# A change to a kernel

A Trainium2 kernel in Tile. Each change is traced through the code before it is run; then its result is given, and at the end why.

## The inputs

From the reference program:

~~~python
kernel_name = 'mk_cond_resid_d1_seqx_r2_855ae6'
def setup_inputs(seed: int=0):
    np.random.seed(seed)
    _w = jnp.asarray
    def _rec_inputs():
        import jax
        import jax.numpy as jnp
        _rk = jax.random.key(seed)
        x = -0.000125 + 0.9999 * jax.random.normal(jax.random.fold_in(_rk, 1), (8, 512, 1024), jnp.float32)
        _lenS = 512 - jax.random.randint(jax.random.fold_in(_rk, 7), (8,), 0, max(1, 512 // 4) + 1, jnp.int32)
        _lenS2 = 512 - jax.random.randint(jax.random.fold_in(_rk, 8), (8,), 0, max(1, 512 // 4) + 1, jnp.int32)
        cond_2048 = 7.82532e-05 + 0.0100527 * jax.random.normal(jax.random.fold_in(_rk, 11), (8, 1024), jnp.float32)
        return (x, cond_2048)
    x, cond_2048 = _rec_inputs()
    def _L0_cond_setup():
        import jax, jax.numpy as jnp
        import numpy as np
        NUM_BLOCKS = 8
        NUM_LAYERS = 4
        EPS = 1e-06
        key = jax.random.key(seed)
        ks = jax.random.split(key, 6)
        B, S, H = (4, 2048, 1024)
        inputs = jax.random.normal(ks[0], (B, S, H), dtype=jnp.float32)
        query_vectors = jax.random.normal(ks[1], (NUM_LAYERS, H), dtype=jnp.float32) * 0.01
        lim = float(np.sqrt(6.0 / (H + H)))
        Wk = jax.random.uniform(ks[2], (H, H), minval=-lim, maxval=lim, dtype=jnp.float32)
        Wo = jax.random.uniform(ks[3], (H, H), minval=-lim, maxval=lim, dtype=jnp.float32)
        rms_weight = jnp.ones((H,), dtype=jnp.float32)
        ln_gamma = jnp.ones((H,), dtype=jnp.float32)
        ln_beta = jnp.zeros((H,), dtype=jnp.float32)
        return {'inputs': inputs, 'layer_idx': 1, 'rms_weight': rms_weight, 'query_vectors': query_vectors, 'Wk': Wk, 'Wo': Wo, 'ln_gamma': ln_gamma, 'ln_beta': ln_beta}
    _L0_cond_all = _L0_cond_setup()
    _L0_cond_in = {k: v for k, v in _L0_cond_all.items() if k in ('rms_weight', 'Wk', 'Wo', 'ln_gamma', 'ln_beta')}
    del _L0_cond_all
    return {'x': x, 'cond_2048': cond_2048, 'L0_cond_rms_weight': _L0_cond_in['rms_weight'], 'L0_cond_Wk': _L0_cond_in['Wk'], 'L0_cond_Wo': _L0_cond_in['Wo'], 'L0_cond_ln_gamma': _L0_cond_in['ln_gamma'], 'L0_cond_ln_beta': _L0_cond_in['ln_beta']}
~~~

## The kernel

This version passes the check below. Parts that the changes do not touch are left out, as marked.

~~~python
from contextlib import ExitStack
import concourse.bass as bass
import concourse.tile as tile
from concourse import mybir
from concourse._compat import with_exitstack
F32 = mybir.dt.float32
BF16 = mybir.dt.bfloat16
AF = mybir.ActivationFunctionType
ALU = mybir.AluOpType
AX = mybir.AxisListType
P = 128
EPS = 1e-6
BIG = 1e30
LAYER = 1
NBLK = 8
GROUPS=(2,2,2,2)
SLOTS = {"x": 14, "A": 2, "big": 3, "s": 2, "lt": 2, "pr": 1, "tab": 2, "blkT": 1,
         "bss": 1, "sm": 1, "sk": 1, "sum": 8, }
KINDS = "AAAAAAAA" + "A" * 24
UNITS=[[(1,"P"),(1,"P"),(2,"P")],[(2,"P"),(2,"P")],[(2,"P"),(2,"P")],[(2,"P"),(1,"P"),(1,"P")]]
LAT = 0.15
EARLY = 0.3
ATT = (1000, 44, 60, 76)
PITCH = 2.45
class Buf:
    def __init__(self, fam, shape, dtype, name, turn=None):
        self.fam, self.shape, self.dtype, self.name, self.turn = fam, shape, dtype, name, turn
        self.users, self.slot, self.t = [], None, None
class Step:
    def __init__(self, name, eng, dur, fn, after, bufs, early, tail):
        self.name, self.eng, self.dur, self.fn = name, eng, dur, fn
        self.after, self.bufs, self.early, self.tail = list(after), list(bufs), early, tail
        self.next, self.due, self.start, self.end, self.fix, self.cap = [], 1e9, None, None, None, 1e9
class Plan:
    def __init__(self, slots):
        self.steps, self.slots = [], dict(slots)
    def add(self, name, eng, dur, fn, after=(), bufs=(), early=0.0, tail=0.0):
        s = Step(name, eng, dur, fn, [a for a in after if a is not None], bufs, early, tail)
        for a in s.after:
            a.next.append(s)
        for b in s.bufs:
            b.users.append(s)
        self.steps.append(s)
        return s
    def order(self):
# ... lines 46 to 48 left out
        rank = {s: min(s.due - s.dur, s.cap) if s.fix is None else s.fix for s in self.steps}
        waiting = {s: len(s.after) for s in self.steps}
        free = {e: 0.0 for e in ("PE", "ACT", "DVE", "POOL", "SP")}
        room = {f: list(range(n)) for f, n in self.slots.items()}
        left = {}
        ready = [s for s in self.steps if not waiting[s]]
        at = {s: 0.0 for s in ready}
        running, done, now = [], [], 0.0
# ... lines 57 to 60 left out
        def fits(s):
            need = {}
            for b in s.bufs:
                if b.slot is None:
                    need[b.fam] = need.get(b.fam, 0) + 1
                    if b.turn is not None and b.turn > min(turns[b.fam]):
                        return False
            return all(len(room[f]) >= n for f, n in need.items())
        while len(done) < len(self.steps):
# ... lines 70 to 76 left out
            while moved:
                moved = False
                for e in free:
# ... lines 80 to 101 left out
                    for n in s.next:
                        waiting[n] -= 1
                        lag = 0.05 if n.eng == e and e != "SP" else LAT + s.tail
                        at[n] = max(at.get(n, 0.0), s.end + lag)
                        if not waiting[n]:
                            ready.append(n)
            later = [t for t in free.values() if t > now + 1e-9] + [at[s] for s in ready if at[s] > now + 1e-9]
# ... lines 109 to 126 left out
):
    nc = tc.nc
    B, S, H = x.shape
    HC = H // P
    QU = H // 4
    HF = QU // 2
    RT = 2
    VEC = 2
    assert sum(GROUPS) == B
    const = ctx.enter_context(tc.tile_pool(name="const", bufs=1))
    flow = ctx.enter_context(tc.tile_pool(name="flow", bufs=1))
    ps = ctx.enter_context(tc.tile_pool(name="ps", bufs=1, space=bass.MemoryType.PSUM))
    ctx.enter_context(tc.manual_schedule())
    plan = Plan(SLOTS)
    def flat(t):
        return t.rearrange("p a b -> p (a b)")
    def buf(fam, shape, name, dtype=F32, turn=None):
        return Buf(fam, shape, dtype, name, turn)
    def T(b):
        if b.t is None:
            pool = ps if b.fam in ("big", "s") else flow
            b.t = pool.tile(b.shape, b.dtype, tag=f"{b.fam}_{b.slot}", name=b.name)
        return b.t
    def fixed(shape, name, dtype=F32):
        return const.tile(shape, dtype, tag=name, name=name)
    xf = x.rearrange("b s h -> (b s) h")
    of = out.rearrange("b s h -> (b s) h")
    groups, at = [], 0
    for n, g in enumerate(GROUPS):
        lo, hi = at * S, (at + g) * S
# ... lines 157 to 162 left out
    sizes = sorted(set(GROUPS))
    GR, BR = 30, 31
    ident = fixed([P, P], "ident")
    diag4 = fixed([P, 32], "diag4")
    gbq = fixed([P, QU], "gbq")
    qw = fixed([P, QU], "qw")
    gam = fixed([P, H], "gam")
    junk = fixed([P, H], "junk", BF16)
    eps_t = fixed([P, 1], "eps_t")
    half_t = fixed([P, 4 * RT], "half_t")
    b_gq = Buf("tab", [P, QU], F32, "gamq")
    own = fixed([P, groups[0]["g"]], "own")
    xs = fixed([P, groups[0]["rows"], 2], "xs")
    pst = fixed([P, 2], "pst")
    bnt = fixed([P, 2, 6], "bnt")
    junkd = fixed([P, H], "junkd", BF16)
    pickgb = fixed([P, 2, P], "pickgb") if 4 in sizes else None
    b_v = Buf("A", [P, 4, QU], F32, "wq")
    b_w = Buf("A", [P, 6, P], F32, "wide")
    wq = lambda i: T(b_v)[:, i, :]
    blk = {g: fixed([P, 32], f"blk{g}") for g in sizes}
    b_s = Buf("A", [P, 4, P], F32, "spread")
    band = {g: fixed([P, P], f"band{g}") for g in sizes}
    pick = {g: fixed([P, 2, P], f"pick{g}") for g in sizes}
    far = {g: fixed([P, 32], f"far{g}") for g in sizes}
    stat = {n: [fixed([P, RT, 2, 32], f"stat{n}_{i}") for i in range(2)] for n in sorted({min(n, 1) * G["g"] for n, G in enumerate(groups)})}
    wkT = fixed([P, HC, H], "wkT")
    woT = fixed([P, HC, H], "woT")
    pool = nc.gpsimd
    def keep(v, pattern, base, mult, op=ALU.is_ge, fill=0.0):
        pool.affine_select(out=v, in_=v, pattern=pattern, compare_op=op, fill=fill, base=base, channel_multiplier=mult)
    def within(v, steps, base, width, fill=0.0):
        keep(v, steps, base, 1, fill=fill)
        keep(v, [[-s, n] for s, n in steps], width - 1 - base, -1, fill=fill)
    def spots(v, pattern, base, fill=1.0):
        keep(v, pattern, base, 1, ALU.not_equal, fill)
    def c_first():
        pool.memset(T(b_v), 0.0)
        pool.memset(gbq, 0.0)
        pool.memset(ident, 0.0)
        spots(ident, [[-1, P]], 0)
    def c_blk(g):
        pool.memset(blk[g], 1.0)
        within(blk[g], [[-16 // g, 32]], 0, 16 // g)
    def c_small():
        pool.memset(eps_t, EPS)
        pool.memset(half_t, -0.5)
        pool.memset(diag4, 0.0)
        for j in range(4):
            spots(diag4, [[-1, 32]], -32 * j)
        pool.memset(T(b_w), 0.0)
        for i, base in ((4, 0), (5, -GR)):
            spots(T(b_w)[:, i, :].rearrange("p (j m) -> p j m", j=4), [[-32, 4], [0, 32]], base)
        spots(T(b_w)[:, 0:4, :], [[-32, 4], [0, P]], -GR)
    def c_far(g):
        pool.memset(far[g], 0.0)
        for j in range(4):
            lo = far[g][32 * j : 32 * j + 32, : NBLK * g].rearrange("p (b n) -> p b n", n=NBLK)
            within(lo, [[-8, g], [0, NBLK]], 0, 8, fill=-BIG)
    def c_spread(g):
        pool.memset(T(b_s), 1.0)
        within(T(b_s).rearrange("p j (m i) -> p j m i", m=g), [[-32, 4], [-8, g], [0, P // g]], 0, 8)
    def c_band(g):
        pool.memset(band[g], 0.0)
        for h in range(2):
            lo = band[g][32 * h : 32 * h + 32].rearrange("p (m i) -> p m i", m=g)
            spots(lo, [[-1, g], [0, P // g]], -VEC)
    def c_pick(g):
        pool.memset(pick[g], 0.0)
        for k in range(2):
            v = pick[g][:, k, :].rearrange("p (r i m) -> p r i m", r=2, i=2)
            u = v[:, :, :, VEC : VEC + g]
            pool.memset(u, 1.0)
            within(u, [[0, 2], [-64, 2], [-8, g]], -32 * k, 8)
            if g == 4:
                pool.memset(pickgb[:, k, :], 0.0)
                v = pickgb[:, k, :].rearrange("p (r i m) -> p r i m", r=2, i=2)
            spots(v[:, :, :, 0:1], [[0, 2], [-64, 2], [0, 1]], -32 * k - GR, fill=-1.0 / H)
            spots(v[:, :, :, 1:2], [[0, 2], [-64, 2], [0, 1]], -32 * k - BR)
    def c_stat(g):
        if not g:
            n = groups[0]["g"]
            pool.memset(own, 1.0)
            within(own, [[-(P // n), n]], 0, P // n)
        for t in stat[g]:
            pool.memset(t, 0.0)
            pool.memset(t[:, :, :, 1:2], 1.0)
            if not g:
                continue
            v = t[:, :, :, VEC : VEC + g]
            pool.memset(v, -1.0)
            within(v, [[0, RT], [0, 2], [-(P // g), g]], 0, P // g)
    first = plan.add("c_first", "POOL", 1.0, c_first, bufs=[b_v])
    c_b = {g: plan.add(f"c_blk{g}", "POOL", 0.5, lambda g=g: c_blk(g)) for g in sizes}
    small = plan.add("c_small", "POOL", 3.0, c_small, bufs=[b_w])
    c_f = {g: plan.add(f"c_far{g}", "POOL", 1.5, lambda g=g: c_far(g)) for g in sizes}
    c_p = {g: plan.add(f"c_pick{g}", "POOL", 1.5, lambda g=g: c_pick(g)) for g in sizes}
    c_sp = {g: plan.add(f"c_spread{g}", "POOL", 2.0, lambda g=g: c_spread(g), bufs=[b_s]) for g in sizes[:1]}
    c_bd = {g: plan.add(f"c_band{g}", "POOL", 0.6, lambda g=g: c_band(g)) for g in sizes}
    c_st = {g: plan.add(f"c_stat{g}", "POOL", 1.2, lambda g=g: c_stat(g)) for g in stat}
    def quarters(v):
        return v.rearrange("(j k) -> j k", j=4)
    def rows(t, k):
        return t.rearrange("(j m) c -> m j c", m=32)[k]
    def load_vectors():
        nc.scalar.dma_start(out=rows(wq(0), 0), in_=quarters(cond[LAYER]))
        nc.scalar.dma_start(out=rows(wq(1), 0), in_=quarters(rms_w))
        nc.scalar.dma_start(out=rows(gbq, GR), in_=quarters(gamma))
        nc.scalar.dma_start(out=rows(gbq, BR), in_=quarters(beta))
        nc.scalar.preload_act_table_set("natural_log_exp_and_others")
    vec = plan.add("vec", "ACT", 3.0, load_vectors, [first], [b_v], tail=2.0)
    rate = 2.45
    stage, xt = {}, {}
    loads = [("w", 0, 0)] + [("x", 0, t) for t in range(groups[0]["rows"] // RT)] + [("w", 0, s) for s in (1, 2, 3)] + [("w", 1, s) for s in range(4)]
    loads += [("x", G["n"], t) for G in groups[1:] for t in range(G["rows"] // RT)]
    prev = None
    for kind, n, t in loads:
        b = buf("x", [P, RT, H], f"{kind}{n}_{t}")
        if kind == "w":
            src = (wk, wo)[n].rearrange("(q r f p) h -> f q p r h", q=2, r=2, f=2, p=P)[t // 2, t % 2]
# ... lines 283 to 295 left out
    def spread_gamma():
        for j in range(4):
            nc.tensor.matmul(T(b_g)[:, j, :], T(b_w)[:, j, :], gbq, start=True, stop=True)
    s = plan.add("pgam", "PE", 2.6, spread_gamma, [vec, small], [b_g, b_w])
    gam_ok = plan.add("gam", "ACT", 1.05, lambda: nc.scalar.copy(gam, flat(T(b_g))), [s], [b_g])
    b_h = buf("s", [P, QU], "pgq")
    s = plan.add("pgq", "PE", 0.7, lambda: nc.tensor.matmul(T(b_h), T(b_w)[:, 5, :], gbq, start=True, stop=True), [vec, small], [b_h, b_w])
    s = plan.add("gamq", "ACT", 0.4, lambda: nc.scalar.copy(T(b_gq), T(b_h)), [s], [b_h, b_gq])
    def gamq_ends():
        for j in range(4):
            keep(T(b_gq)[32 * j : 32 * j + 32, :], [[0, QU]], GR - 1, -1, fill=1.0)
    gamq_ok = plan.add("gamq1", "POOL", 1.6, gamq_ends, [s], [b_gq])
    turned = {}
    def turn(which, s):
        sb, ld = stage[which, s]
        wT = (wkT, woT)[which].rearrange("p c (q f k) -> p c q f k", q=4, f=2)
        parts = []
        for h4 in range(2):
            pt = buf("big", [P, 4, RT * P], f"pt{which}_{s}_{h4}")
            def go(h4=h4, pt=pt):
                for c in range(4):
                    for r in range(RT):
                        nc.tensor.transpose(
                            T(pt)[:, c, r * P : (r + 1) * P], T(sb)[:, r, bass.ts(4 * h4 + c, P)], ident
                        )
            def evac(h4=h4, pt=pt):
                dst = wT[:, 4 * h4 : 4 * h4 + 4, 2 * (s % 2) : 2 * (s % 2) + 2, s // 2, :]
                src = T(pt).rearrange("p c (r k) -> p c r k", r=RT)
                (nc.scalar.copy if h4 == 0 else nc.vector.tensor_copy)(dst, src)
            a = plan.add(f"tr{which}_{s}_{h4}", "PE", 1.04, go, [ld, first], [sb, pt])
            parts.append(plan.add(
                f"ev{which}_{s}_{h4}", ("ACT", "DVE")[h4], (1.0, 1.2)[h4], evac, [a], [pt]
            ))
        turned[which, s] = parts
# ... lines 330 to 334 left out
    def attention(G):
        n, g, early = G["n"], G["g"], 2.0
        NB = NBLK * g
        def add(*a, **k):
            st = plan.add(*a, early=EARLY, **k)
            st.cap = ATT[n]
            return st
        bs = buf("s", [P, QU], f"bs{n}")
        nt = G["rows"] // RT
        last = groups[n - 1]["pc_ok"] if n else None
        for t in range(nt):
            xb, ld = xt[n, t]
            def sums(t=t, xb=xb):
                for r in range(RT):
                    for j in range(4):
                        nc.tensor.matmul(
                            T(bs)[32 * j : 32 * j + 32, :], blk[g], T(xb)[:, r, bass.ts(j, QU)],
                            start=(t == 0 and r == 0), stop=(t == nt - 1 and r == RT - 1),
                        )
            last = add(f"bs{n}_{t}", "PE", 1.0, sums, [ld, c_b[g], last], [bs, xb])
        bss = buf("bss", [P, QU], f"bss{n}")
        a = add(f"bss{n}", "ACT", 0.4, lambda: nc.scalar.copy(T(bss), T(bs)), [last], [bs, bss])
        pblk = buf("s", [P, 2, P], f"pblk{n}")
        def to_columns():
            for c in range(2):
                nc.tensor.transpose(T(pblk)[:, c, :], T(bss)[:, bass.ts(c, P)], ident)
        a = add(f"pblk{n}", "PE", 0.42, to_columns, [a, first], [pblk, bss])
        blkT = buf("blkT", [P, 2, 4, 32], f"blkT{n}")
# ... lines 363 to 365 left out
        )
        def product(dst, wT, qs, lo, hi, cs=(0, HC)):
            for c in range(*cs):
                for j in qs:
                    nc.tensor.matmul(
                        dst[32 * j : 32 * j + 32, lo:hi], T(blkT)[:, c % 2, c // 2, :],
                        wT[:, c, j * QU + lo : j * QU + hi], start=(c == 0), stop=(c == HC - 1),
                    )
        keys = buf("s", [P, QU], f"keys{n}")
        parts = ((0, HF, (0, HC), (0, 1)), (HF, QU, (0, HC), (2, 3)))
        if n:
            parts = [(0, QU, (2 * i, 2 * i + 2), range(4)) for i in range(4)]
        k = None
        for i, (lo, hi, cs, need) in enumerate(parts):
            k = add(
                f"keys{n}_{i}", "PE", 3.8 / len(parts),
                lambda lo=lo, hi=hi, cs=cs: product(T(keys), wkT, range(4), lo, hi, cs),
                [cols, k, *(p for s in need for p in turned[0, s])], [keys, blkT],
            )
        sm = buf("sm", [P, 68], f"sm{n}")
        sk = buf("sk", [P, 2], f"sk{n}")
        ss = lambda: T(sm)[:, 0:1]
        rk = lambda: T(sm)[:, 1 : 1 + NB]
# ... lines 389 to 403 left out
        def over_partitions():
            nc.tensor.matmul(row(0), ss().to_broadcast([P, P]), diag4[:, :NB], start=True, stop=True)
            nc.tensor.matmul(row(1), T(sk)[:, 0:1].to_broadcast([P, P]), diag4[:, :NB], start=True, stop=False)
            nc.tensor.matmul(row(1), ident, far[g][:, :NB], start=False, stop=True)
        pc_ok = add(f"pc{n}", "PE", 0.82, over_partitions, [a1, a2, small, c_f[g]], [pc, sm, sk])
        G["pc_ok"] = pc_ok
        def rms():
            nc.scalar.activation(lv(), row(0), AF.Ln, bias=eps_t, scale=1.0 / H)
            nc.scalar.activation(rk(), lv(), AF.Exp, scale=-0.5)
        a = add(f"rk{n}", "ACT", 0.5, rms, [pc_ok], [pc, sm])
        def scores():
            nc.vector.scalar_tensor_tensor(row(2), row(1), -1.0, rk(), ALU.mult, ALU.mult)
            nc.vector.tensor_reduce(T(sk)[:, 0:1], row(2), AX.X, ALU.min)
# ... lines 417 to 422 left out
        def weights():
            nc.vector.reciprocal(one(17), one(16))
            nc.vector.scalar_tensor_tensor(
                row(1), row(0), one(17), diag4[:, :NB], ALU.mult, ALU.mult, accum_out=wc()
            )
        w_ok = add(f"wt{n}", "DVE", 0.5, weights, [a], [pc, sk])
        V = buf("s", [P, QU], f"V{n}")
        pr = buf("pr", [P, QU], f"pr{n}")
        pb = buf("big", [P, 4, QU], f"pb{n}")
        ptab = buf("s", [P, 2, QU], f"ptab{n}")
        tab = buf("tab", [P, 2 * QU], f"tab{n}")
        G["pb"], G["tab"] = pb, tab
        def scaled(lo, hi):
            if g == 4:
                nc.vector.tensor_scalar(T(pr)[:, lo:hi], T(V)[:, lo:hi], wc(), None, ALU.mult)
            else:
                nc.vector.scalar_tensor_tensor(
                    T(pr)[:, lo:hi], T(V)[:, lo:hi], wc(), gbq[:, lo:hi], ALU.mult, ALU.add
                )
        def spread_out(lo, hi):
            for j in range(4):
                nc.tensor.matmul(T(pb)[:, j, lo:hi], T(b_s)[:, j, :], T(pr)[:, lo:hi], start=True, stop=True)
        def spread_tab():
            for h in range(2):
                r = slice(32 * h, 32 * h + 32)
                nc.tensor.matmul(flat(T(pb)[:, 2 * h : 2 * h + 2, :]), band[g][r, :], T(tab)[r, :], start=True, stop=True)
        v = None
        ends = []
        if n == 0:
            c = None
            for f in range(2):
                v = add(
                    f"V{n}_{f}", "PE", 1.9, lambda f=f: product(T(V), woT, range(4), f * HF, f * HF + HF),
                    [cols, c, pc_ok, *turned[1, 2 * f], *turned[1, 2 * f + 1]], [V, blkT],
                )
                c = add(f"pr{n}_{f}", "DVE", 0.35, lambda f=f: scaled(f * HF, f * HF + HF), [v, w_ok, vec], [V, pr, sk])
                ends.append(add(
                    f"pb{n}_{f}", "PE", 1.16, lambda f=f: spread_out(f * HF, f * HF + HF), [c, c_sp[g]], [pb, pr, b_s]
                ))
        else:
            wo_ok = [p for s in range(4) for p in turned[1, s]]
            for q in range(4):
                v = add(
                    f"V{n}_{q}", "PE", 0.95,
                    lambda q=q: product(T(V), woT, range(4), 0, QU, (2 * q, 2 * q + 2)), [cols, pc_ok, v, *wo_ok], [V, blkT],
                )
            c = add(f"pr{n}", "DVE", 0.45, lambda: scaled(0, QU), [v, w_ok, vec], [V, pr, sk])
        rows_of = pr
        if n == 0:
            rows_of = buf("bss", [P, QU], f"prg{n}")
            c = add(
                f"prg{n}", "POOL", 0.65, lambda: pool.tensor_tensor(T(rows_of), T(pr), T(b_gq), ALU.mult), [c, gamq_ok],
                [rows_of, pr, b_gq],
            )
        def table():
            for k in range(2):
                nc.tensor.matmul(T(ptab)[:, k, :], pick[g][:, k, :], T(rows_of), start=True, stop=g < 4)
                if g == 4:
                    nc.tensor.matmul(T(ptab)[:, k, :], pickgb[:, k, :], gbq, start=False, stop=True)
        a = add(f"ptab{n}", "PE", 1.05 if g < 4 else 2.0, table, [c, c_p[g]], [ptab, rows_of])
        G["tab_ok"] = add(f"tab{n}", "ACT", 0.6, lambda: nc.scalar.copy(T(tab), flat(T(ptab))), [a], [ptab, tab])
        if n:
            ends = [add(f"pb{n}", "PE", 0.9, spread_tab, [G["tab_ok"], c_bd[g]], [pb, tab])]
        G["pb_ok"] = ends
        if n == 0:
            def spread_stats():
                for h in range(2):
                    nc.vector.bn_stats(out=bnt[:, h, :], in_=flat(T(pb)[:, 2 * h : 2 * h + 2, :]))
                nc.vector.bn_aggr(out=pst, in_=bnt)
                nc.vector.tensor_scalar(pst[:, 1:2], pst[:, 1:2], EPS, None, ALU.add)
            G["pst_ok"] = add("pst", "DVE", 1.7, spread_stats, ends, [pb])
    used = {g: 0 for g in stat}
    last_use = {}
    def unit(G, tiles, how):
        n, g = G["n"], G["g"]
        add = plan.add
        NU = RT * len(tiles)
        k0 = G["first"] + RT * tiles[0]
        sums = buf("sum", [P, 4, NU], f"sum{k0}")
        at = lambda i: (xt[n, tiles[i // RT]][0], i % RT)
        X = lambda i: T(at(i)[0])[:, at(i)[1], :]
        sq, ys = [], []
        if n == 0:
            dotted(G, tiles, how, sums, X)
            return
        for i in range(NU):
            xb, ld = xt[n, tiles[i // RT]]
            y = add(
                f"y{k0 + i}", "DVE", 1.15,
                lambda i=i: nc.vector.scalar_tensor_tensor(
                    X(i), X(i), 1.0, flat(T(G["pb"])), ALU.mult, ALU.add, accum_out=T(sums)[:, 0, i : i + 1]
                ), [ld, *G["pb_ok"]], [xb, sums, G["pb"]],
            )
            ys.append(y)
            sq.append(add(
                f"sq{k0 + i}", "ACT", 1.27,
                lambda i=i: nc.scalar.activation(
                    junk, X(i), AF.Square, bias=T(sums)[:, 0, i : i + 1], scale=-float(H),
                    accum_out=T(sums)[:, 1, i : i + 1],
                ), [y], [xb, sums],
            ))
        def std():
            v = T(sums)
            if how == "P":
                pool.tensor_scalar(v[:, 2, :], v[:, 1, :], 1.0 / H**3, EPS, ALU.mult, ALU.add)
                pool.tensor_tensor(v[:, 3, :], v[:, 2, :], half_t[:, :NU], ALU.pow)
            else:
                nc.scalar.activation(v[:, 2, :], v[:, 1, :], AF.Ln, bias=eps_t, scale=1.0 / H**3)
                nc.scalar.activation(v[:, 3, :], v[:, 2, :], AF.Exp, scale=-0.5)
        if how == "P":
            rs = add(f"std{k0}", "POOL", 1.3 if NU > 2 else 1.0, std, [*sq, small], [sums])
        else:
            rs = add(f"std{k0}", "ACT", 0.45, std, [*sq, small], [sums])
        for t in tiles:
            pair(G, t, sums, RT * (t - tiles[0]), ys, rs)
    def dotted(G, tiles, how, sums, X):
        add = plan.add
        NU = RT * len(tiles)
        i0 = RT * tiles[0]
        mean, var = xs[:, i0 : i0 + NU, 0], xs[:, i0 : i0 + NU, 1]
        dots = []
        for i in range(NU):
            xb, ld = xt[0, tiles[i // RT]]
            def moments(i=i):
                for h in range(2):
                    nc.vector.bn_stats(out=bnt[:, h, :], in_=X(i)[:, bass.ts(h, 2 * QU)])
                nc.vector.bn_aggr(out=xs[:, i0 + i, :], in_=bnt)
            a = add(f"xs{i0 + i}", "DVE", 1.5, moments, [ld], [xb])
            dots.append(add(
                f"y{i0 + i}", "DVE", 1.15,
                lambda i=i: nc.vector.scalar_tensor_tensor(
                    junkd, X(i), xs[:, i0 + i, 0:1], flat(T(G["pb"])), ALU.subtract, ALU.mult,
                    accum_out=T(sums)[:, 0, i : i + 1],
                ), [a, *G["pb_ok"]], [xb, sums, G["pb"]],
            ))
        def gather():
            v = T(sums)
            pool.tensor_scalar(v[:, 1, :], v[:, 0, :], 2.0 / H, pst[:, 1:2], ALU.mult, ALU.add)
            pool.tensor_tensor(v[:, 1, :], v[:, 1, :], var, ALU.add)
            pool.tensor_scalar(v[:, 0, :], mean, pst[:, 0:1], float(H), ALU.add, ALU.mult)
        def std():
            v = T(sums)
            if how == "P":
                pool.tensor_tensor(v[:, 3, :], v[:, 1, :], half_t[:, :NU], ALU.pow)
            else:
                nc.scalar.activation(v[:, 2, :], v[:, 1, :], AF.Ln)
                nc.scalar.activation(v[:, 3, :], v[:, 2, :], AF.Exp, scale=-0.5)
        a = add(f"va{i0}", "POOL", 0.65, gather, [*dots, G["pst_ok"], small], [sums])
        if how == "P":
            rs = add(f"std{i0}", "POOL", 1.0, std, [a], [sums])
        else:
            rs = add(f"std{i0}", "ACT", 0.45, std, [a], [sums])
        for t in tiles:
            pair(G, t, sums, RT * (t - tiles[0]), None, rs)
    def pair(G, t, sums, o, ys, rs):
        n, g = G["n"], G["g"]
        xb, ld = xt[n, t]
        k0 = G["first"] + RT * t
        add = plan.add
        X = lambda r: T(xb)[:, r, :]
        sg = g if n else 0
        i = used[sg] % 2
        used[sg] += 1
        st = stat[sg][i]
        seen = (lambda r: ys[o + r]) if n else (lambda r: ld)
        def means():
            v = T(sums)[:, :, o : o + RT]
            pool.tensor_tensor(
                st[:, :, :, 0], v[:, 0, :].unsqueeze(2).to_broadcast([P, RT, 2]),
                v[:, 3, :].unsqueeze(2).to_broadcast([P, RT, 2]), ALU.mult,
            )
            if n == 0:
                for h in range(2):
                    pool.tensor_tensor(
                        st[:, :, h, VEC : VEC + g], v[:, 3, :].unsqueeze(2).to_broadcast([P, RT, g]),
                        own.unsqueeze(1).to_broadcast([P, RT, g]), ALU.mult,
                    )
        a = add(f"mu{k0}", "POOL", 0.22 if n else 0.65, means, [rs, c_st[sg], last_use.get((sg, i))], [sums])
        pl = buf("s", [P, P], f"pl{k0}")
        a = add(
            f"pl{k0}", "PE", 0.35,
            lambda: nc.tensor.transpose(T(pl), st.rearrange("p r i k -> p (r i k)"), ident), [a], [pl],
        )
        last_use[sg, i] = a
        lt = buf("lt", [P, P], f"lt{k0}")
        lt_ok = add(f"lt{k0}", "ACT", 0.27, lambda: nc.scalar.copy(T(lt), T(pl)), [a], [pl, lt])
        C = [buf("big", [P, 2, 2 * QU], f"C{k0 + r}", turn=k0) for r in range(RT)]
        A = [buf("A", [P, H], f"A{k0 + r}", turn=k0 + r) for r in range(RT)]
        at_A = lambda r: T(A[r])
        if n == 0 and "G" in KINDS[k0 : k0 + RT]:
            A = [buf("x", [P, RT, H], f"A{k0}")] * RT
            at_A = lambda r: T(A[r])[:, r, :]
        scale = lambda r: T(sums)[:, 3, o + r : o + r + 1]
        kinds = KINDS[k0 : k0 + RT]
        m, need, fin = [None] * RT, [lt_ok, G["tab_ok"]], []
        for r, kind in enumerate(kinds):
            if kind in "AP":
                a = add(
# ... lines 621 to 639 left out
            elif kind == "G":
# ... lines 641 to 643 left out
                )
        def whole(r, start, stop):
            for h in range(2):
                nc.tensor.matmul(T(C[r])[:, h, :], ident, X(r)[:, bass.ts(h, 2 * QU)], start=start, stop=stop)
        for r, kind in enumerate(kinds):
            if kind == "G":
                need.append(add(
                    f"I{k0 + r}", "PE", 1.9, lambda r=r: whole(r, True, False), [seen(r)], [C[r], xb]
                ))
        def outer():
            for r, kind in enumerate(kinds):
                for h in range(2):
                    lo = 32 * (2 * r + h)
                    nc.tensor.matmul(
                        T(C[r])[:, h, :], T(lt)[lo : lo + 32, :], T(G["tab"])[lo : lo + 32, :],
                        start=kind != "G", stop=kind != "P",
                    )
        c = add(f"C{k0}", "PE", 1.1, outer, need, [*C, lt, G["tab"]])
        for r, kind in enumerate(kinds):
            if kind == "G":
                fin.append(add(
                    f"f{k0 + r}", "DVE", 1.15,
                    lambda r=r: nc.vector.scalar_tensor_tensor(
                        X(r), at_A(r), scale(r), flat(T(C[r])), ALU.mult, ALU.add
                    ), [c, m[r]], [C[r], A[r], xb, sums],
                ))
            elif kind == "P":
# ... lines 671 to 673 left out
                ))
            else:
                fin.append(add(
                    f"f{k0 + r}", "DVE", 1.15,
                    lambda r=r: nc.vector.tensor_tensor(X(r), X(r), flat(T(C[r])), ALU.add), [c, m[r]], [C[r], xb],
                ))
        st_ = add(
            f"st{k0}", "SP", rate, lambda: nc.sync.dma_start(out=G["out_v"][t], in_=T(xb)), fin, [xb], tail=1.8,
        )
        st_.due = 60.0 + PITCH * (k0 + 2)
    for G in groups:
        attention(G)
        at = 0
        for n, how in UNITS[G["n"]]:
            unit(G, list(range(at, at + n)), how)
            at += n
# ... lines 690 to 693 left out
    block_attn_resid_kernel.plan = done
_INS = [
    "x", "cond_2048", "L0_cond_rms_weight", "L0_cond_Wk", "L0_cond_Wo", "L0_cond_ln_gamma", "L0_cond_ln_beta",
]
_OUTS = [((8, 512, 1024), "float32")]
def kernel(**inputs):
# ... lines 700 to 706 left out
    for name in _INS:
        a = _np.ascontiguousarray(inputs[name])
        arrays[f"in_{name}_dram"] = a
        args.append(nc.dram_tensor(f"in_{name}_dram", a.shape, _mybir.dt.from_np(a.dtype), kind="ExternalInput").ap())
    for i, (shape, dtype) in enumerate(_OUTS):
        dt = _mybir.dt.from_np(_np.dtype(dtype))
        args.append(nc.dram_tensor(f"out_{i}_dram", shape, dt, kind="ExternalOutput").ap())
# ... lines 714 to 719 left out
~~~

## The check

Each version is built for the chip and then run in the instruction-level simulator with its race detector on. The run must end, and the outputs must be finite and agree with the reference within bounds. A version can fail by a data race, a semaphore race, a deadlock, NaN or inf, wrong values, a read of memory that it has not written, or a refusal by the build. The simulator fills memory that was never written with NaN and refuses most reads of bytes that still belong to an earlier tile. Tile gives a tile its slot at its first write; tiles of one tag take their slots in the order in which the code first writes them, while other ready work may be reordered; a deadlock over slots is found when the kernel is built.

## Change 1, to the kernel above

~~~diff
--- before.py
+++ after.py
@@ -13,11 +13,15 @@
 BIG = 1e30
 LAYER = 1
 NBLK = 8
-GROUPS=(2,2,2,2)
-SLOTS = {"x": 14, "A": 2, "big": 3, "s": 2, "lt": 2, "pr": 1, "tab": 2, "blkT": 1,
+GROUPS = (2, 2, 4)
+SLOTS = {"x": 13, "A": 2, "big": 3, "s": 2, "lt": 2, "pr": 1, "tab": 2, "blkT": 1,
          "bss": 1, "sm": 1, "sk": 1, "sum": 8, }
-KINDS = "AAAAAAAA" + "A" * 24
-UNITS=[[(1,"P"),(1,"P"),(2,"P")],[(2,"P"),(2,"P")],[(2,"P"),(2,"P")],[(2,"P"),(1,"P"),(1,"P")]]
+LOADS = "w00 w01 x00 x01 x02 x03 w02 w03 w10 w11 w12 w13"
+WARM = 12
+FORMS = "eey"
+STATS = "DDDDDADADDDDDDDD"
+KINDS = "DDAAAAAAGGAAAAGG" + "AAAD" * 4
+UNITS = [[(2, "A")] * 2, [(2, "A")] * 2, [(2, "A")] * 4]
 LAT = 0.15
 EARLY = 0.3
 ATT = (1000, 44, 60, 76)
@@ -170,10 +174,12 @@
     junk = fixed([P, H], "junk", BF16)
     eps_t = fixed([P, 1], "eps_t")
     half_t = fixed([P, 4 * RT], "half_t")
-    b_gq = Buf("tab", [P, QU], F32, "gamq")
-    own = fixed([P, groups[0]["g"]], "own")
-    xs = fixed([P, groups[0]["rows"], 2], "xs")
-    pst = fixed([P, 2], "pst")
+    dots = [G for G in groups if FORMS[G["n"]] == "e"]
+    gamq = {g == 4: fixed([P, QU], f"gamq{g}") for g in {G["g"] for G in dots}}
+    own = {g: fixed([P, g], f"own{g}") for g in {G["g"] for G in dots}}
+    for G in dots:
+        G["xs"] = fixed([P, G["rows"], 4], f"xs{G['n']}")
+        G["pst"] = fixed([P, 2], f"pst{G['n']}")
     bnt = fixed([P, 2, 6], "bnt")
     junkd = fixed([P, H], "junkd", BF16)
     pickgb = fixed([P, 2, P], "pickgb") if 4 in sizes else None
@@ -181,11 +187,15 @@
     b_w = Buf("A", [P, 6, P], F32, "wide")
     wq = lambda i: T(b_v)[:, i, :]
     blk = {g: fixed([P, 32], f"blk{g}") for g in sizes}
-    b_s = Buf("A", [P, 4, P], F32, "spread")
-    band = {g: fixed([P, P], f"band{g}") for g in sizes}
+    direct = sorted({G["g"] for G in groups if not G["n"] or G in dots})
+    spread = {g: fixed([P, 4, P], f"spread{g}") for g in direct}
+    band = {g: fixed([P, P], f"band{g}") for g in sorted({G["g"] for G in groups[1:] if G not in dots})}
     pick = {g: fixed([P, 2, P], f"pick{g}") for g in sizes}
     far = {g: fixed([P, 32], f"far{g}") for g in sizes}
-    stat = {n: [fixed([P, RT, 2, 32], f"stat{n}_{i}") for i in range(2)] for n in sorted({min(n, 1) * G["g"] for n, G in enumerate(groups)})}
+    stat = {
+        k: [fixed([P, RT, 2, 32], f"stat{k[0]}{k[1]}_{i}") for i in range(2)]
+        for k in sorted({(FORMS[G["n"]], G["g"]) for G in groups})
+    }
     wkT = fixed([P, HC, H], "wkT")
     woT = fixed([P, HC, H], "woT")
     pool = nc.gpsimd
@@ -220,8 +230,8 @@
             lo = far[g][32 * j : 32 * j + 32, : NBLK * g].rearrange("p (b n) -> p b n", n=NBLK)
             within(lo, [[-8, g], [0, NBLK]], 0, 8, fill=-BIG)
     def c_spread(g):
-        pool.memset(T(b_s), 1.0)
-        within(T(b_s).rearrange("p j (m i) -> p j m i", m=g), [[-32, 4], [-8, g], [0, P // g]], 0, 8)
+        pool.memset(spread[g], 1.0)
+        within(spread[g].rearrange("p j (m i) -> p j m i", m=g), [[-32, 4], [-8, g], [0, P // g]], 0, 8)
     def c_band(g):
         pool.memset(band[g], 0.0)
         for h in range(2):
@@ -239,27 +249,25 @@
                 v = pickgb[:, k, :].rearrange("p (r i m) -> p r i m", r=2, i=2)
             spots(v[:, :, :, 0:1], [[0, 2], [-64, 2], [0, 1]], -32 * k - GR, fill=-1.0 / H)
             spots(v[:, :, :, 1:2], [[0, 2], [-64, 2], [0, 1]], -32 * k - BR)
-    def c_stat(g):
-        if not g:
-            n = groups[0]["g"]
-            pool.memset(own, 1.0)
-            within(own, [[-(P // n), n]], 0, P // n)
-        for t in stat[g]:
+    def c_stat(form, g):
+        if form == "e":
+            pool.memset(own[g], 1.0)
+            within(own[g], [[-(P // g), g]], 0, P // g)
+        for t in stat[form, g]:
             pool.memset(t, 0.0)
             pool.memset(t[:, :, :, 1:2], 1.0)
-            if not g:
-                continue
-            v = t[:, :, :, VEC : VEC + g]
-            pool.memset(v, -1.0)
-            within(v, [[0, RT], [0, 2], [-(P // g), g]], 0, P // g)
+            if form == "y":
+                v = t[:, :, :, VEC : VEC + g]
+                pool.memset(v, -1.0)
+                within(v, [[0, RT], [0, 2], [-(P // g), g]], 0, P // g)
     first = plan.add("c_first", "POOL", 1.0, c_first, bufs=[b_v])
     c_b = {g: plan.add(f"c_blk{g}", "POOL", 0.5, lambda g=g: c_blk(g)) for g in sizes}
     small = plan.add("c_small", "POOL", 3.0, c_small, bufs=[b_w])
     c_f = {g: plan.add(f"c_far{g}", "POOL", 1.5, lambda g=g: c_far(g)) for g in sizes}
     c_p = {g: plan.add(f"c_pick{g}", "POOL", 1.5, lambda g=g: c_pick(g)) for g in sizes}
-    c_sp = {g: plan.add(f"c_spread{g}", "POOL", 2.0, lambda g=g: c_spread(g), bufs=[b_s]) for g in sizes[:1]}
-    c_bd = {g: plan.add(f"c_band{g}", "POOL", 0.6, lambda g=g: c_band(g)) for g in sizes}
-    c_st = {g: plan.add(f"c_stat{g}", "POOL", 1.2, lambda g=g: c_stat(g)) for g in stat}
+    c_sp = {g: plan.add(f"c_spread{g}", "POOL", 2.0, lambda g=g: c_spread(g)) for g in spread}
+    c_bd = {g: plan.add(f"c_band{g}", "POOL", 0.6, lambda g=g: c_band(g)) for g in band}
+    c_st = {k: plan.add(f"c_stat{k[0]}{k[1]}", "POOL", 1.2, lambda k=k: c_stat(*k)) for k in stat}
     def quarters(v):
         return v.rearrange("(j k) -> j k", j=4)
     def rows(t, k):
@@ -273,7 +281,7 @@
     vec = plan.add("vec", "ACT", 3.0, load_vectors, [first], [b_v], tail=2.0)
     rate = 2.45
     stage, xt = {}, {}
-    loads = [("w", 0, 0)] + [("x", 0, t) for t in range(groups[0]["rows"] // RT)] + [("w", 0, s) for s in (1, 2, 3)] + [("w", 1, s) for s in range(4)]
+    loads = [(c[0], int(c[1]), int(c[2])) for c in LOADS.split()]
     loads += [("x", G["n"], t) for G in groups[1:] for t in range(G["rows"] // RT)]
     prev = None
     for kind, n, t in loads:
@@ -300,11 +308,20 @@
     gam_ok = plan.add("gam", "ACT", 1.05, lambda: nc.scalar.copy(gam, flat(T(b_g))), [s], [b_g])
     b_h = buf("s", [P, QU], "pgq")
     s = plan.add("pgq", "PE", 0.7, lambda: nc.tensor.matmul(T(b_h), T(b_w)[:, 5, :], gbq, start=True, stop=True), [vec, small], [b_h, b_w])
-    s = plan.add("gamq", "ACT", 0.4, lambda: nc.scalar.copy(T(b_gq), T(b_h)), [s], [b_h, b_gq])
-    def gamq_ends():
-        for j in range(4):
-            keep(T(b_gq)[32 * j : 32 * j + 32, :], [[0, QU]], GR - 1, -1, fill=1.0)
-    gamq_ok = plan.add("gamq1", "POOL", 1.6, gamq_ends, [s], [b_gq])
+    gamq_ok = {}
+    for k in gamq:
+        gamq_ok[k] = plan.add(f"gamq{k}", "ACT", 0.4, lambda k=k: nc.scalar.copy(gamq[k], T(b_h)), [s], [b_h])
+    if False in gamq:
+        def gamq_ends():
+            for j in range(4):
+                keep(gamq[False][32 * j : 32 * j + 32, :], [[0, QU]], GR - 1, -1, fill=1.0)
+        gamq_ok[False] = plan.add("gamq1", "POOL", 1.6, gamq_ends, [gamq_ok[False]])
+    b_u = buf("big", [P, 4, P], "unread")
+    def warm():
+        for i in range(WARM):
+            nc.tensor.matmul(T(b_u)[:, i % 4, :], ident, ident, start=True, stop=True)
+    if WARM:
+        plan.add("warm", "PE", 4.6, warm, [first], [b_u])
     turned = {}
     def turn(which, s):
         sb, ld = stage[which, s]
@@ -351,7 +368,7 @@
                             T(bs)[32 * j : 32 * j + 32, :], blk[g], T(xb)[:, r, bass.ts(j, QU)],
                             start=(t == 0 and r == 0), stop=(t == nt - 1 and r == RT - 1),
                         )
-            last = add(f"bs{n}_{t}", "PE", 1.0, sums, [ld, c_b[g], last], [bs, xb])
+            last = add(f"bs{n}_{t}", "PE", 1.05, sums, [ld, c_b[g], last], [bs, xb])
         bss = buf("bss", [P, QU], f"bss{n}")
         a = add(f"bss{n}", "ACT", 0.4, lambda: nc.scalar.copy(T(bss), T(bs)), [last], [bs, bss])
         pblk = buf("s", [P, 2, P], f"pblk{n}")
@@ -378,7 +395,7 @@
         k = None
         for i, (lo, hi, cs, need) in enumerate(parts):
             k = add(
-                f"keys{n}_{i}", "PE", 3.8 / len(parts),
+                f"keys{n}_{i}", "PE", 3.88 / len(parts),
                 lambda lo=lo, hi=hi, cs=cs: product(T(keys), wkT, range(4), lo, hi, cs),
                 [cols, k, *(p for s in need for p in turned[0, s])], [keys, blkT],
             )
@@ -441,7 +458,7 @@
                 )
         def spread_out(lo, hi):
             for j in range(4):
-                nc.tensor.matmul(T(pb)[:, j, lo:hi], T(b_s)[:, j, :], T(pr)[:, lo:hi], start=True, stop=True)
+                nc.tensor.matmul(T(pb)[:, j, lo:hi], spread[g][:, j, :], T(pr)[:, lo:hi], start=True, stop=True)
         def spread_tab():
             for h in range(2):
                 r = slice(32 * h, 32 * h + 32)
@@ -452,27 +469,29 @@
             c = None
             for f in range(2):
                 v = add(
-                    f"V{n}_{f}", "PE", 1.9, lambda f=f: product(T(V), woT, range(4), f * HF, f * HF + HF),
+                    f"V{n}_{f}", "PE", 1.94, lambda f=f: product(T(V), woT, range(4), f * HF, f * HF + HF),
                     [cols, c, pc_ok, *turned[1, 2 * f], *turned[1, 2 * f + 1]], [V, blkT],
                 )
                 c = add(f"pr{n}_{f}", "DVE", 0.35, lambda f=f: scaled(f * HF, f * HF + HF), [v, w_ok, vec], [V, pr, sk])
                 ends.append(add(
-                    f"pb{n}_{f}", "PE", 1.16, lambda f=f: spread_out(f * HF, f * HF + HF), [c, c_sp[g]], [pb, pr, b_s]
+                    f"pb{n}_{f}", "PE", 1.16, lambda f=f: spread_out(f * HF, f * HF + HF), [c, c_sp[g]], [pb, pr]
                 ))
         else:
             wo_ok = [p for s in range(4) for p in turned[1, s]]
             for q in range(4):
                 v = add(
-                    f"V{n}_{q}", "PE", 0.95,
+                    f"V{n}_{q}", "PE", 0.97,
                     lambda q=q: product(T(V), woT, range(4), 0, QU, (2 * q, 2 * q + 2)), [cols, pc_ok, v, *wo_ok], [V, blkT],
                 )
             c = add(f"pr{n}", "DVE", 0.45, lambda: scaled(0, QU), [v, w_ok, vec], [V, pr, sk])
+            if G in dots:
+                ends = [add(f"pb{n}", "PE", 1.85, lambda: spread_out(0, QU), [c, c_sp[g]], [pb, pr])]
         rows_of = pr
-        if n == 0:
+        if G in dots:
             rows_of = buf("bss", [P, QU], f"prg{n}")
             c = add(
-                f"prg{n}", "POOL", 0.65, lambda: pool.tensor_tensor(T(rows_of), T(pr), T(b_gq), ALU.mult), [c, gamq_ok],
-                [rows_of, pr, b_gq],
+                f"prg{n}", "POOL", 0.65, lambda: pool.tensor_tensor(T(rows_of), T(pr), gamq[g == 4], ALU.mult),
+                [c, gamq_ok[g == 4]], [rows_of, pr],
             )
         def table():
             for k in range(2):
@@ -481,17 +500,18 @@
                     nc.tensor.matmul(T(ptab)[:, k, :], pickgb[:, k, :], gbq, start=False, stop=True)
         a = add(f"ptab{n}", "PE", 1.05 if g < 4 else 2.0, table, [c, c_p[g]], [ptab, rows_of])
         G["tab_ok"] = add(f"tab{n}", "ACT", 0.6, lambda: nc.scalar.copy(T(tab), flat(T(ptab))), [a], [ptab, tab])
-        if n:
-            ends = [add(f"pb{n}", "PE", 0.9, spread_tab, [G["tab_ok"], c_bd[g]], [pb, tab])]
+        if n and G not in dots:
+            ends = [add(f"pb{n}", "PE", 1.12, spread_tab, [G["tab_ok"], c_bd[g]], [pb, tab])]
         G["pb_ok"] = ends
-        if n == 0:
+        if G in dots:
+            pst = G["pst"]
             def spread_stats():
                 for h in range(2):
                     nc.vector.bn_stats(out=bnt[:, h, :], in_=flat(T(pb)[:, 2 * h : 2 * h + 2, :]))
                 nc.vector.bn_aggr(out=pst, in_=bnt)
                 nc.vector.tensor_scalar(pst[:, 1:2], pst[:, 1:2], EPS, None, ALU.add)
-            G["pst_ok"] = add("pst", "DVE", 1.7, spread_stats, ends, [pb])
-    used = {g: 0 for g in stat}
+            G["pst_ok"] = add(f"pst{n}", "DVE", 1.7, spread_stats, ends, [pb])
+    used = {k: 0 for k in stat}
     last_use = {}
     def unit(G, tiles, how):
         n, g = G["n"], G["g"]
@@ -502,7 +522,7 @@
         at = lambda i: (xt[n, tiles[i // RT]][0], i % RT)
         X = lambda i: T(at(i)[0])[:, at(i)[1], :]
         sq, ys = [], []
-        if n == 0:
+        if G in dots:
             dotted(G, tiles, how, sums, X)
             return
         for i in range(NU):
@@ -537,24 +557,47 @@
             pair(G, t, sums, RT * (t - tiles[0]), ys, rs)
     def dotted(G, tiles, how, sums, X):
         add = plan.add
+        n, xs, pst = G["n"], G["xs"], G["pst"]
         NU = RT * len(tiles)
         i0 = RT * tiles[0]
+        k0 = G["first"] + i0
         mean, var = xs[:, i0 : i0 + NU, 0], xs[:, i0 : i0 + NU, 1]
-        dots = []
-        for i in range(NU):
-            xb, ld = xt[0, tiles[i // RT]]
-            def moments(i=i):
-                for h in range(2):
-                    nc.vector.bn_stats(out=bnt[:, h, :], in_=X(i)[:, bass.ts(h, 2 * QU)])
-                nc.vector.bn_aggr(out=xs[:, i0 + i, :], in_=bnt)
-            a = add(f"xs{i0 + i}", "DVE", 1.5, moments, [ld], [xb])
-            dots.append(add(
-                f"y{i0 + i}", "DVE", 1.15,
-                lambda i=i: nc.vector.scalar_tensor_tensor(
-                    junkd, X(i), xs[:, i0 + i, 0:1], flat(T(G["pb"])), ALU.subtract, ALU.mult,
-                    accum_out=T(sums)[:, 0, i : i + 1],
-                ), [a, *G["pb_ok"]], [xb, sums, G["pb"]],
-            ))
+        dot = []
+        for t in range(len(tiles)):
+            xb, ld = xt[n, tiles[t]]
+            two = range(RT * t, RT * t + RT)
+            if STATS[(k0 + RT * t) // RT] == "D":
+                def moments(i):
+                    for h in range(2):
+                        nc.vector.bn_stats(out=bnt[:, h, :], in_=X(i)[:, bass.ts(h, 2 * QU)])
+                    nc.vector.bn_aggr(out=xs[:, i0 + i, 0:2], in_=bnt)
+                ok = [add(f"xs{k0 + i}", "DVE", 1.5, lambda i=i: moments(i), [ld], [xb]) for i in two]
+            else:
+                ok = []
+                for i in two:
+                    v = xs[:, i0 + i, :]
+                    a = add(
+                        f"xa{k0 + i}", "ACT", 1.27,
+                        lambda i=i, v=v: nc.scalar.activation(junk, X(i), AF.Copy, accum_out=v[:, 2:3]), [ld], [xb],
+                    )
+                    ok.append(add(
+                        f"xb{k0 + i}", "ACT", 1.27,
+                        lambda i=i, v=v: nc.scalar.activation(
+                            junk, X(i), AF.Square, bias=v[:, 2:3], scale=-float(H), accum_out=v[:, 3:4]
+                        ), [a], [xb],
+                    ))
+                def moments(i):
+                    nc.scalar.mul(xs[:, i0 + i : i0 + i + RT, 0], xs[:, i0 + i : i0 + i + RT, 2], 1.0 / H)
+                    nc.scalar.mul(xs[:, i0 + i : i0 + i + RT, 1], xs[:, i0 + i : i0 + i + RT, 3], 1.0 / H**3)
+                ok = [add(f"xs{k0 + RT * t}", "ACT", 0.45, lambda t=t: moments(RT * t), ok)]
+            for i in two:
+                dot.append(add(
+                    f"y{k0 + i}", "DVE", 1.15,
+                    lambda i=i: nc.vector.scalar_tensor_tensor(
+                        junkd, X(i), xs[:, i0 + i, 0:1], flat(T(G["pb"])), ALU.subtract, ALU.mult,
+                        accum_out=T(sums)[:, 0, i : i + 1],
+                    ), [*ok, *G["pb_ok"]], [xb, sums, G["pb"]],
+                ))
         def gather():
             v = T(sums)
             pool.tensor_scalar(v[:, 1, :], v[:, 0, :], 2.0 / H, pst[:, 1:2], ALU.mult, ALU.add)
@@ -567,11 +610,11 @@
             else:
                 nc.scalar.activation(v[:, 2, :], v[:, 1, :], AF.Ln)
                 nc.scalar.activation(v[:, 3, :], v[:, 2, :], AF.Exp, scale=-0.5)
-        a = add(f"va{i0}", "POOL", 0.65, gather, [*dots, G["pst_ok"], small], [sums])
+        a = add(f"va{k0}", "POOL", 0.65, gather, [*dot, G["pst_ok"], small], [sums])
         if how == "P":
-            rs = add(f"std{i0}", "POOL", 1.0, std, [a], [sums])
+            rs = add(f"std{k0}", "POOL", 1.0, std, [a], [sums])
         else:
-            rs = add(f"std{i0}", "ACT", 0.45, std, [a], [sums])
+            rs = add(f"std{k0}", "ACT", 0.45, std, [a], [sums])
         for t in tiles:
             pair(G, t, sums, RT * (t - tiles[0]), None, rs)
     def pair(G, t, sums, o, ys, rs):
@@ -580,24 +623,24 @@
         k0 = G["first"] + RT * t
         add = plan.add
         X = lambda r: T(xb)[:, r, :]
-        sg = g if n else 0
+        sg = (FORMS[n], g)
         i = used[sg] % 2
         used[sg] += 1
         st = stat[sg][i]
-        seen = (lambda r: ys[o + r]) if n else (lambda r: ld)
+        seen = (lambda r: ld) if G in dots else (lambda r: ys[o + r])
         def means():
             v = T(sums)[:, :, o : o + RT]
             pool.tensor_tensor(
                 st[:, :, :, 0], v[:, 0, :].unsqueeze(2).to_broadcast([P, RT, 2]),
                 v[:, 3, :].unsqueeze(2).to_broadcast([P, RT, 2]), ALU.mult,
             )
-            if n == 0:
+            if G in dots:
                 for h in range(2):
                     pool.tensor_tensor(
                         st[:, :, h, VEC : VEC + g], v[:, 3, :].unsqueeze(2).to_broadcast([P, RT, g]),
-                        own.unsqueeze(1).to_broadcast([P, RT, g]), ALU.mult,
+                        own[g].unsqueeze(1).to_broadcast([P, RT, g]), ALU.mult,
                     )
-        a = add(f"mu{k0}", "POOL", 0.22 if n else 0.65, means, [rs, c_st[sg], last_use.get((sg, i))], [sums])
+        a = add(f"mu{k0}", "POOL", 0.65 if G in dots else 0.22, means, [rs, c_st[sg], last_use.get((sg, i))], [sums])
         pl = buf("s", [P, P], f"pl{k0}")
         a = add(
             f"pl{k0}", "PE", 0.35,
@@ -609,7 +652,7 @@
         C = [buf("big", [P, 2, 2 * QU], f"C{k0 + r}", turn=k0) for r in range(RT)]
         A = [buf("A", [P, H], f"A{k0 + r}", turn=k0 + r) for r in range(RT)]
         at_A = lambda r: T(A[r])
-        if n == 0 and "G" in KINDS[k0 : k0 + RT]:
+        if G in dots and "G" in KINDS[k0 : k0 + RT]:
             A = [buf("x", [P, RT, H], f"A{k0}")] * RT
             at_A = lambda r: T(A[r])[:, r, :]
         scale = lambda r: T(sums)[:, 3, o + r : o + r + 1]
@@ -648,7 +691,7 @@
         for r, kind in enumerate(kinds):
             if kind == "G":
                 need.append(add(
-                    f"I{k0 + r}", "PE", 1.9, lambda r=r: whole(r, True, False), [seen(r)], [C[r], xb]
+                    f"I{k0 + r}", "PE", 1.9, lambda r=r: whole(r, True, False), [seen(r), *G["pb_ok"]], [C[r], xb]
                 ))
         def outer():
             for r, kind in enumerate(kinds):
@@ -658,7 +701,7 @@
                         T(C[r])[:, h, :], T(lt)[lo : lo + 32, :], T(G["tab"])[lo : lo + 32, :],
                         start=kind != "G", stop=kind != "P",
                     )
-        c = add(f"C{k0}", "PE", 1.1, outer, need, [*C, lt, G["tab"]])
+        c = add(f"C{k0}", "PE", 1.14, outer, need, [*C, lt, G["tab"]])
         for r, kind in enumerate(kinds):
             if kind == "G":
                 fin.append(add(
@@ -677,10 +720,16 @@
                     f"f{k0 + r}", "DVE", 1.15,
                     lambda r=r: nc.vector.tensor_tensor(X(r), X(r), flat(T(C[r])), ALU.add), [c, m[r]], [C[r], xb],
                 ))
-        st_ = add(
+        if k0 + RT == S * B // P:
+            for r in range(RT):
+                add(
+                    f"st{k0 + r}", "SP", rate / 2, lambda r=r: nc.sync.dma_start(out=G["out_v"][t][:, r], in_=X(r)),
+                    [fin[r]], [xb], tail=1.8,
+                ).due = 60.0 + PITCH * (k0 + 1 + r)
+            return
+        add(
             f"st{k0}", "SP", rate, lambda: nc.sync.dma_start(out=G["out_v"][t], in_=T(xb)), fin, [xb], tail=1.8,
-        )
-        st_.due = 60.0 + PITCH * (k0 + 2)
+        ).due = 60.0 + PITCH * (k0 + 2)
     for G in groups:
         attention(G)
         at = 0
~~~

### Trace

1. The diff in order, with no judgement.
 - Constants: `GROUPS = (2, 2, 4)`, x slots 14 to 13, new `LOADS`, `WARM`, `FORMS = "eey"`, `STATS`, `KINDS`, `UNITS`.
 - Tiles: `gamq`, `own`, `spread` and `band` become dicts. `xs` and `pst` become per group, and `xs` is now `[P, rows, 4]`. `stat` is keyed by (form, g).
 - Builders: `c_spread` writes the fixed `spread[g]`, and `c_stat` takes the form.
 - Loads come from `LOADS`. `gamq` is filled by ACT and then POOL. `warm` writes a "big" PSUM buffer.
 - Attention: duration changes, a direct `pb` for group 1, `prg` and `pst` per group.
 - `dotted`: ACT moments for the tiles marked "A", and `moments` takes an argument.
 - `pair`: `own[g]`, "G" temporaries from x slots, `I` also waits for `pb_ok`, and the last store is split by row.

2. Group geometry. S is 512, so each sample has 4 row blocks. Groups 0, 1, 2 have 8, 8, 16 rows, first rows 0, 8, 16, and 4, 4, 8 pair tiles at `RT = 2`. `[(2, "A")] * 2` covers tiles 0..3 twice over, and `* 4` covers 0..7. `KINDS` has 16 + 16 = 32 letters; `STATS` has 16, one per pair. `LOADS` names w00..w03, w10..w13 and x00..x03 once each, which is every `stage` and group-0 entry. The counts agree.

3. New names and their writers. `sizes` is [2, 4], `dots` is groups 0 and 1, so `gamq` has only key False, `own` key 2, `spread` key 2, `band` key 4, and `stat` keys ("e", 2) and ("y", 4). Is any key missing at a reader? `spread[g]` is read for n = 0, 1 with g = 2, behind `c_sp[g]`; `band[4]` only for n = 2, behind `c_bd[4]`; `gamq[g == 4]` is `gamq[False]`, written by the copy and then by `keep`, behind `gamq_ok[False]`. `own[2]` is written in `c_stat("e", 2)` and read behind `c_st[sg]`. `pickgb` exists since 4 is in `sizes`; its `memset` and spots run in `c_pick(4)`, which `ptab2` waits for. All readers have a writer. How the group dicts are built is left out, so membership `G in dots` is taken at its plain meaning.

4. Warm-up. `T(b_u)` is [P, 4, 128] fp32, 2048 bytes, one bank. Twelve matmuls write 128-column quarters with `start=True, stop=True`, and nothing reads them. By the Trainium skill's PSUM page a `first_mm` clears bits, not data, and nothing in that bank accumulates. `ident` is written in `c_first`, named by `[first]`. No harm there.

5. Space. `spread` adds 2048 bytes per partition, `gamq` 1024, `pick[4]` 1024, `pickgb` 1024, and the small tiles a few hundred, while one x slot of 2 * 1024 * 4 = 8192 bytes goes. The total shrinks.

6. ACT moments arithmetic. `AF.Copy` with `accum_out=v[:, 2:3]` gives the row sum s. `Square` with scale -H and bias s gives (s - Hx)^2, whose sum is H^3 times the variance, and it lands in `v[:, 3:4]`. `nc.scalar.mul` by 1/H and 1/H**3 puts mean and variance in columns 0 and 1. The scalings are right, both are SBUF operands, and `xa` precedes `xb` through `[a]`.

7. Which function does a step call? The loop over `t` defines `def moments(i)` in either branch, so `moments` is one variable of the `dotted` frame. The steps hold `lambda i=i: moments(i)` and `lambda t=t: moments(RT * t)`. These bind `i` or `t`, but not `moments`. Are they called inside `plan.add`? No: `add` only passes `fn` to `Step(...)`, which stores it in `self.fn`, and `T(b)` needs `b.slot`, which is None until `order` assigns it. Emission therefore follows the return of `dotted`, and each lambda finds the last binding made in its unit.

8. Group 0 by hand. k0 = 0 takes `STATS[0]`, `STATS[1]` = D, D; k0 = 4 takes `STATS[2]`, `STATS[3]` = D, D. The last `moments` is the same DVE body, with `i0` and `X` of the same unit. Correct.

9. Group 1, first unit: k0 = 8, i0 = 0. t = 0 takes `STATS[4]` = D and adds `xs8`, `xs9` as `lambda i=i: moments(i)`. Then t = 1 takes `STATS[5]` = A and rebinds `moments` to the ACT body. On emission `xs8` runs `nc.scalar.mul(xs[:, 0:2, 0], xs[:, 0:2, 2], 1.0 / H)` and the same from column 3. The second unit, k0 = 12, i0 = 4, has `STATS[6]`, `STATS[7]` = D, A, and does likewise for rows 4 and 5.

10. Does anything write columns 2 and 3 of rows 0, 1, 4, 5 of that `xs`? The D body would write only `0:2`, and is no longer reached. `xa10`, `xb10`, `xa11`, `xb11` write rows 2 and 3; `xa14`.. write rows 6 and 7. No memset covers `xs`. Those bytes are never written, so the reads give the simulator's NaN fill. `xs1` is a fixed tile under its own tag, so an earlier tile of that tag does not explain it.

11. Where the NaN goes. `y8` uses `xs[:, 0, 0:1]` as its scalar and accumulates into `sums`; `gather` adds `mean` and `var`; `std` takes Ln and Exp; `st` and `lt` carry it into the C matmul and the output. No select or max filters it on the printed path. The step is also planned for DVE while its instructions sit on ACT, but ordering of instructions comes from tracked accesses, so this costs only time.

12. Remaining places. `I` with `[seen(r), *G["pb_ok"]]` only adds edges. The last pair has k0 + 2 = 32, and its two stores write disjoint `[:, r]` rows behind `fin[r]`. Kinds "D" use the left-out lines of `pair`; parts of `order` and `kernel` are left out as well. Slot order over 13 x slots cannot be fully replayed, and nothing printed shows a cycle.

13. Weighing. The late-bound `moments` is certain on every schedule: four rows of group 1 get statistics from unwritten columns. A deadlock over x slots is only possible. The fault is in essence an unwritten read, but the bytes lie in the tile's own slot, which the simulator fills with NaN, so it should appear first as NaN from `nc.scalar.mul`. The forecast is NaN on the way, with the unwritten-read label as the close rival.

Verdict before the run: it produces NaN or inf (chance of passing: 3 in 100).

### Result

The version read memory that it had not written, or went out of bounds.

~~~text
RuntimeError: Attempt to read data for sbuf tensor xs1_78 (id: 18) accessed memory that's uninitialized
~~~

## Trying a fix

Steps 7 to 10 found this fault: `xs1_78` is group 1's `xs`, whose columns 2 and 3 the late-bound ACT `moments` reads for rows 0, 1, 4 and 5. Each D step must keep its own body; binding `moments` as a lambda default supplies that, in both branches.

~~~diff
--- before.py
+++ after.py
@@ -572,5 +572,7 @@
                         nc.vector.bn_stats(out=bnt[:, h, :], in_=X(i)[:, bass.ts(h, 2 * QU)])
                     nc.vector.bn_aggr(out=xs[:, i0 + i, 0:2], in_=bnt)
-                ok = [add(f"xs{k0 + i}", "DVE", 1.5, lambda i=i: moments(i), [ld], [xb]) for i in two]
+                ok = [
+                    add(f"xs{k0 + i}", "DVE", 1.5, lambda i=i, moments=moments: moments(i), [ld], [xb]) for i in two
+                ]
             else:
                 ok = []
@@ -590,5 +592,5 @@
                     nc.scalar.mul(xs[:, i0 + i : i0 + i + RT, 0], xs[:, i0 + i : i0 + i + RT, 2], 1.0 / H)
                     nc.scalar.mul(xs[:, i0 + i : i0 + i + RT, 1], xs[:, i0 + i : i0 + i + RT, 3], 1.0 / H**3)
-                ok = [add(f"xs{k0 + RT * t}", "ACT", 0.45, lambda t=t: moments(RT * t), ok)]
+                ok = [add(f"xs{k0 + RT * t}", "ACT", 0.45, lambda t=t, moments=moments: moments(RT * t), ok)]
             for i in two:
                 dot.append(add(
~~~

With the default bound at definition, `xs8`, `xs9`, `xs12` and `xs13` run `bn_stats` and `bn_aggr` and write columns 0 and 1, while columns 2 and 3 are read only after `xa` and `xb` wrote them. No tile or step count changes. The remaining risk is a fault hidden so far: slot order over 13 x slots with the "G" temporaries, or the "D" kinds in lines left out. Chance of passing: 85 in 100.

The patched version passed the check.

The run confirms that with the body bound at each step the check passes, with `STATS`, `KINDS` and 13 x slots as the change set them; the patched version was not run on a chip. The patch cures the fault and gives up nothing. The second hunk alters no call here, since no unit has a "D" tile after an "A" tile; no run tested it alone.

## Why change 1 failed

The deciding rules are Python's late binding, seen in the code, and the refusal of an unwritten read, seen in the message. Before the change only one body of `moments` existed, defined with `i=i`, and the step stored the function object itself, so no later definition could replace it.

A chip would be harmed by the failing version (not run): `bn_stats` never runs for those four rows, so their mean and variance come from leftover bytes.

The trace in hindsight. The forecast had the true cause but the wrong kind of failure: it expected NaN, while the simulator refused the read. Steps 7 and 9 decided the case, with step 10 in so far as it finds those bytes never written.

Step 1, false in a detail without effect: `band` does not become a dict, since it was already one over `sizes`; only its keys change. Step 2, likewise without effect: `[(2, "A")] * 2` covers tiles 0..3 once, as two units of two tiles, not "twice over". Step 10, false: "the reads give the simulator's NaN fill"; the read was stopped as uninitialized. Step 13, false: "it should appear first as NaN"; no NaN was reported, and lying in the tile's own slot did not exempt the bytes.

Step 11's NaN path was thus not reached. Step 12 rested on left-out lines of `order`, `pair` and `kernel`. A deadlock over slots is found when the kernel is built, and the failing version reached the simulator, so the x-slot doubt of steps 12 and 13 is settled: there was no such deadlock. The patched version keeps the 13 slots, the forms and the kinds, and passed, so the check found no second fault behind the first.

To carry over. Where a stored lambda calls a helper whose name may be bound again before the lambda runs, as in two branches of a loop, resolve the name at emission time, and check that the body then found is the one meant for that step and reads only bytes already written. An unwritten read in a fixed tile by an instruction such as `nc.scalar.mul` is then to be expected as a refused read, as here, before any NaN.
